# A change to a kernel

A Trainium2 kernel in Tile. Each change is traced through the code before it is run; then its result is given, and at the end why.

## The inputs

From the reference program:

~~~python
kernel_name = 'mk_adaln_ffn_d2_seqx_r4_6b55d6'
~~~

The reference program's inputs, by name, type and shape:

~~~text
x: float32 [16, 256, 512]
cond_2048: float32 [16, 512]
L0_cond_rms_weight: float32 [512]
L0_cond_Wk: float32 [512, 512]
L0_cond_Wo: float32 [512, 512]
L0_cond_ln_gamma: float32 [512]
L0_cond_ln_beta: float32 [512]
L0_ffn_w1: float32 [2048, 512]
L0_ffn_w2: float32 [2048, 512]
L0_ffn_w3: float32 [512, 2048]
L1_ffn_Wr: float32 [512, 8]
L1_ffn_We: float32 [8, 512, 512]
L1_ffn_be: float32 [8, 512]
~~~

## The kernel

This version passes the check below.

~~~python
from contextlib import ExitStack
import numpy as np
import concourse.bass as bass
import concourse.tile as tile
from concourse import mybir
from concourse._compat import with_exitstack
from concourse.bass_types import dram_disjoint_views
F32 = mybir.dt.float32
BF16 = mybir.dt.bfloat16
I32 = mybir.dt.int32
U32 = mybir.dt.uint32
F8 = mybir.dt.float8e4
ET = mybir.EngineType
AF = mybir.ActivationFunctionType
ALU = mybir.AluOpType
AX = mybir.AxisListType
P = 128
MAGIC = 12582912.0
BIG = 3.0e38
TOP = 2
PH = 8
NBLK = 8
FAR = 1.0e6
LATE = PH
@with_exitstack
def adaln_ffn_kernel(ctx: ExitStack, tc: tile.TileContext, t: dict, out: bass.AP):
    nc = tc.nc
    x = t["x"]
    NB, _, _, C = x.shape
    B, NT = t["batch_of"].shape[1], NB * P * PH
    S = NT // B
    KC = C // P
    FF = t["w1T"].shape[1]
    KF = FF // P
    NF = FF // 512
    NE = t["We"].shape[0]
    RB = B // NB
    UR = P // RB
    UA = S // NBLK // PH
    AB = P // UA
    GC = P // PH
    NG = C // GC
    TAPS = t["cond"].shape[0]
    LAGS = TAPS // PH + 1
    assert UR * RB == P and S == UR * PH and AB * UA == P and TAPS % PH == 0
    x_v = x
    out_v = out[0:NT, :].rearrange("(n u p) c -> n u p c", u=P, p=PH)
    ROW = C + 3
    UPDATES = range(1, NB + 1)
    NS = TOP * NT // P + NE - 1
    RS = NT + P
    const = ctx.enter_context(tc.tile_pool(name="const", bufs=1))
    small = ctx.enter_context(tc.tile_pool(name="small", bufs=2))
    xp = ctx.enter_context(tc.tile_pool(name="xp", bufs=2))
    first_c = tc.alloc_tile_pool(name="first_c", bufs=1, side="right")
    work = tc.alloc_tile_pool(name="work", bufs=2, side="right")
    dram = ctx.enter_context(tc.tile_pool(name="dram", bufs=1, space=bass.MemoryType.DRAM))
    ps_mm = ctx.enter_context(tc.tile_pool(name="ps_mm", bufs=4, space=bass.MemoryType.PSUM))
    ps_o = ctx.enter_context(tc.tile_pool(name="ps_o", bufs=1, space=bass.MemoryType.PSUM))
    ps_t = ctx.enter_context(tc.tile_pool(name="ps_t", bufs=2, space=bass.MemoryType.PSUM))
    ps_c = ctx.enter_context(tc.tile_pool(name="ps_c", bufs=1, space=bass.MemoryType.PSUM))
    def psum(pool, shape, dtype=F32):
        return pool.tile(shape, dtype, name="acc_ps", tag="ps")
    sync = mybir.DependencyInfo(mybir.DependencyClass.Sync, mybir.DependencyReason.DATA)
    in_turn = mybir.DependencyInfo(mybir.DependencyClass.NoSync, mybir.DependencyReason.DATA)
    def given(pool, name, shape, engine):
        it = pool.tile(shape, F32, name=name)
        engine.dma_start(out=it, in_=t[name])
        return it
    ident = given(const, "ident", [P, P], nc.sync)
    ident16 = const.tile([P, P], BF16, name="ident16")
    nc.vector.tensor_copy(ident16, ident)
    ones = const.tile([P, P], F32, name="ones")
    nc.vector.memset(ones, 1.0)
    neg_half = const.tile([P, 2], F32, name="neg_half")
    nc.vector.memset(neg_half, -0.5)
    neg_magic = const.tile([P, 1], F32, name="neg_magic")
    nc.vector.memset(neg_magic, -MAGIC)
    w1q = first_c.tile([P, KC, FF], F8, name="w1q")
    w2q = first_c.tile([P, KC, FF], F8, name="w2q")
    w3q = first_c.tile([P, KF, C], F8, name="w3q")
    wm = [const.tile([P, 1], F32, name=f"wm{i}") for i in range(3)]
    gamma = first_c.tile([P, C], F32, name="gamma")
    beta = first_c.tile([P, C], F32, name="beta")
    def inv_sqrt(y, a):
        return nc.gpsimd.tensor_tensor(y, a, neg_half[: a.shape[0], : a.shape[1]], ALU.pow)
    proj_d = dram.tile([B, C], F32, name="proj_d")
    routed = nc.dram_tensor("routed", (NE * RS + P, ROW), F32, kind="Internal").ap()
    to_read, *rv = dram_disjoint_views(routed[:, :], TOP * PH * NB + NE + 2)
    rv = iter(rv)
    routings = []
    out_x1, *add_v = dram_disjoint_views(out, 1 + 2 * NS)
    add_v = iter(add_v)
    stored = []
    X = [None] * NB
    def load_x(n, engine):
        X[n] = xp.tile([P, PH, C], F32, tag="x", name="xt")
        for p in range(0, PH, 2):
            engine.dma_start(out=X[n][:, p : p + 2, :], in_=x_v[n][:, p : p + 2, :])
    cond = tc.alloc_tile_pool(name="cond", bufs=1)
    load_x(0, nc.sync)
    wk = cond.tile([P, KC, C], F32, name="wk")
    nc.sync.dma_start(out=wk, in_=t["WkT"].rearrange("(k p) f -> p k f", p=P))
    blk = given(cond, "blk", [P, t["blk"].shape[1]], nc.scalar)
    rms_c = given(cond, "rms_c", [P, KC], nc.scalar)
    query_c = given(cond, "query_c", [P, KC], nc.scalar)
    batch_of = given(cond, "batch_of", [P, B], nc.scalar)
    wo = cond.tile([P, KC, C], F32, name="wo")
    minus_half = cond.tile([1, AB * (NB - 1)], F32, name="minus_half")
    nc.gpsimd.memset(minus_half, -0.5)
    nc.gpsimd.tensor_tensor(minus_half[:, 0:1], ones[0:1, 0:1], neg_half[0:1, 0:1], ALU.pow)
    nc.gpsimd.memset(minus_half[:, 0:1], -0.5)
    big = tc.alloc_tile_pool(name="big", bufs=2)
    def order_behind(late, *early):
        for it in early:
            tc.add_manual_dep(late.ins, it.ins.name, in_turn, reason="an engine's order")
    class Weight:
        def __init__(self, i, name, wq, by_rows):
            self.i, self.wq, self.by_rows = i, wq, by_rows
            self.width = wq.shape[1] * wq.shape[2]
            self.st = big.tile(list(wq.shape), F32, tag="big", name="st")
            self.part = small.tile([P, 4], F32, tag="part", bufs=3, name="part")
            src = t[name].rearrange("(k p) f -> p k f", p=P)
            for c in range(4):
                nc.sync.dma_start(out=self.chunk(self.st, c), in_=self.chunk(src, c))
            self.acts = {}
        def chunk(self, it, c):
            if self.by_rows:
                return it[:, bass.ts(c, it.shape[1] // 4), :]
            return it[:, :, bass.ts(c, it.shape[2] // 4)]
        def sums(self, on_vector=()):
            for c in range(4):
                chunk, part = self.chunk(self.st, c), self.part[:, c : c + 1]
                if c in on_vector:
                    nc.vector.tensor_reduce(part, chunk, AX.XY, ALU.add, apply_absolute_value=True)
                else:
                    junk = work.tile([P, 4, 512], BF16, tag="hq", name="junk")
                    self.acts[c] = nc.scalar.activation(junk, chunk, AF.Abs, accum_out=part)
            tot_ps = psum(ps_t, [P, 4])
            nc.tensor.matmul(tot_ps, lhsT=ones, rhs=self.part, start=True, stop=True)
            tot = small.tile([P, 1], F32, tag="s1", bufs=3)
            nc.vector.tensor_reduce(tot, tot_ps, AX.X, ALU.add)
            nc.vector.tensor_scalar(wm[self.i], tot, 1.0 / (P * self.width), 1e-5, ALU.mult, ALU.max)
            self.scale = const.tile([P, 1], F32, name=f"wscale{self.i}")
            nc.vector.reciprocal(self.scale, wm[self.i])
        def quantise(self, c, *behind):
            s = self.chunk(self.st, c)
            d = nc.vector.tensor_scalar(s, s, self.scale, 1.0, ALU.mult, ALU.min)
            order_behind(d, *behind)
            nc.vector.tensor_scalar(s, s, -1.0, MAGIC, ALU.max, ALU.add)
            nc.scalar.activation(
                self.chunk(self.wq, c), s, AF.Identity, bias=neg_magic, saturate=False
            )
    marks, pb_ps = {}, []
    pbs = [None] * NB
    def phase_sum(engine, xs, less_urgent=False):
        it = cond.tile([P, C], F32, tag="phase_sum", bufs=NB - 1, name="phase_sum")
        for ps in (range(1, PH // 2), range(PH // 2, PH)):
            for p in ps:
                a = engine.tensor_tensor(it, xs[:, 0, :] if p == 1 else it, xs[:, p, :], ALU.add)
                if less_urgent and p == ps[0]:
                    order_behind(a, last_small[-1])
            yield it
    def attention(n0, n1, sums):
        R = (n1 - n0) * AB
        b0, nb = n0 * RB, (n1 - n0) * RB
        spans = [blk[:, AB * (NB - 2 - i) : AB * (NB - 2 - i) + R] for i in range(n1 - n0)]
        ends = [{"start": i == 0, "stop": i == n1 - n0 - 1} for i in range(n1 - n0)]
        brT_ps = psum(ps_t, [P, KC, R])
        for k in range(KC):
            for xs, mark, end in zip(sums, spans, ends):
                nc.tensor.matmul(brT_ps[:, k, :], lhsT=xs[:, bass.ts(k, P)], rhs=mark, **end)
        brT = cond.tile([P, KC, R], F32, tag="brT")
        nc.vector.tensor_copy(brT, brT_ps)
        yield
        kT_ps = psum(ps_c, [P, KC, R])
        for f in range(KC):
            for k in range(KC):
                nc.tensor.matmul(
                    kT_ps[:, f, :], lhsT=wk[:, k, bass.ts(f, P)], rhs=brT[:, k, :],
                    start=(k == 0), stop=(k == KC - 1),
                )
        sq = cond.tile([P, KC, R], F32, tag="sq")
        nc.scalar.activation(sq, kT_ps, AF.Square)
        kT = cond.tile([P, KC, R], F32, tag="kT")
        nc.vector.tensor_copy(kT, kT_ps)
        yield
        br_ps = psum(ps_o, [R, C])
        for xs, mark, end in zip(sums, spans, ends):
            nc.tensor.matmul(br_ps, lhsT=mark, rhs=xs, **end)
        br = cond.tile([R, C], F32, tag="br")
        nc.scalar.copy(br, br_ps)
        row_ps = psum(ps_t, [1, 2, R])
        for f in range(KC):
            nc.tensor.matmul(
                row_ps[:, 0, :], lhsT=ones[:, 0:1], rhs=sq[:, f, :], start=(f == 0), stop=(f == KC - 1)
            )
        for f in range(KC):
            nc.tensor.matmul(
                row_ps[:, 1, :], lhsT=wq[:, f : f + 1], rhs=kT[:, f, :], start=(f == 0), stop=(f == KC - 1)
            )
        krms = cond.tile([1, R], F32, tag="krms")
        nc.vector.tensor_scalar(krms, row_ps[:, 0, :], 1.0 / C, 1e-6, ALU.mult, ALU.add)
        nc.gpsimd.tensor_tensor(krms, krms, minus_half[:, 0:R], ALU.pow)
        yield
        rows = [1, nb, NBLK]
        row = cond.tile(rows, F32, tag="row")
        nc.vector.tensor_tensor(row.rearrange("o b n -> o (b n)"), row_ps[:, 1, :], krms, ALU.mult)
        rmax = cond.tile([1, nb, 1], F32, tag="rmax")
        nc.vector.tensor_reduce(rmax, row, AX.X, ALU.max)
        nc.vector.tensor_tensor(row, row, rmax.broadcast_to(rows), ALU.subtract)
        rexp = cond.tile(rows, F32, tag="rexp")
        marks["exp", n0] = nc.scalar.activation(rexp, row, AF.Exp)
        rsum = cond.tile([1, nb, 1], F32, tag="rsum")
        nc.vector.tensor_reduce(rsum, rexp, AX.X, ALU.add)
        nc.vector.reciprocal(rsum, rsum)
        attn = cond.tile(rows, F32, tag="attn")
        nc.vector.tensor_tensor(attn, rexp, rsum.broadcast_to(rows), ALU.mult)
        yield
        col_ps = psum(ps_t, [R, 1])
        nc.tensor.matmul(
            col_ps, lhsT=attn.rearrange("o b n -> o (b n)"), rhs=ones[0:1, 0:1], start=True, stop=True
        )
        col = small.tile([R, 1], F32, tag="s1", bufs=3)
        nc.vector.tensor_copy(col, col_ps)
        amat = cond.tile([R, nb], F32, tag="amat")
        nc.vector.tensor_scalar(amat, batch_of[:R, :nb], col, None, ALU.mult)
        att_ps = psum(ps_t, [P, KC, nb])
        for k in range(KC):
            nc.tensor.matmul(
                att_ps[:, k, :], lhsT=br[:, bass.ts(k, P)], rhs=amat, start=True, stop=True
            )
        if n0 == 0:
            each = [P, KC, UR, nb]
            att = cond.tile(each, F32, tag="att_each")
            nc.vector.tensor_copy(att, att_ps.unsqueeze(2).broadcast_to(each))
            att = att.rearrange("p k u b -> p k (u b)")
        else:
            att = cond.tile([P, KC, nb], F32, tag="att")
            nc.vector.tensor_copy(att, att_ps)
        yield
        proj_ps = psum(ps_c, [att.shape[2], C])
        for k in range(KC):
            nc.tensor.matmul(
                proj_ps, lhsT=att[:, k, :], rhs=wo[:, k, :], start=(k == 0), stop=(k == KC - 1)
            )
        if n0 == 0:
            pbs[0] = work.tile([P, C], F32, tag="pb", bufs=1, name="pb")
            marks["pb"] = nc.scalar.copy(pbs[0], proj_ps)
            pb_ps.append(proj_ps)
        else:
            proj = cond.tile([nb, C], F32, tag="proj")
            nc.vector.tensor_copy(proj, proj_ps)
            nc.sync.dma_start(out=proj_d[b0 : b0 + nb, :], in_=proj)
        yield
    last_small = []
    def quant_scale(ss, mx, width, n):
        ms = small.tile([P, n], F32, tag=f"ms{n}")
        nc.gpsimd.tensor_scalar(ms, ss, 1.0 / width, 1e-6, ALU.mult, ALU.add)
        r = small.tile([P, n], F32, tag=f"r{n}")
        last_small.append(inv_sqrt(r, ms))
        am = small.tile([P, n], F32, tag=f"am{n}")
        nc.vector.tensor_tensor(am, mx, r, ALU.mult)
        dq = small.tile([P, n], F32, tag=f"dq{n}")
        nc.vector.tensor_scalar(dq, am, 1e-5, 1.0 / 127.0, ALU.max, ALU.mult)
        iq = small.tile([P, n], F32, tag=f"iq{n}")
        nc.vector.reciprocal(iq, dq)
        sc = small.tile([P, n], F32, tag=f"sc{n}")
        nc.vector.tensor_tensor(sc, iq, r, ALU.mult)
        return sc, dq
    norm = {}
    qTs = {}
    hs, hqs, hqTs, c3s = {}, {}, {}, {}
    def layernorm(i):
        n, p0 = divmod(2 * i, PH)
        if p0 == 0 and n > 0:
            pbs[n] = work.tile([P, C], F32, tag="pb", bufs=1, name="pb")
            for r in range(RB):
                nc.sync.dma_start(
                    out=pbs[n][r:P:RB, :], in_=proj_d[n * RB + r].partition_broadcast(UR)
                )
        xt = X[n][:, p0 : p0 + 2, :]
        y = work.tile([P, 2, C], F32, tag="y", bufs=1)
        st = small.tile([P, 2, 6], F32, tag="bn")
        mv = small.tile([P, 2, 2], F32, tag="mv")
        for j in range(2):
            adder = nc.vector if i == 0 else nc.gpsimd
            adder.tensor_tensor(y[:, j, :], xt[:, j, :], pbs[n] if i else pb_ps[0], ALU.add)
            nc.vector.bn_stats(st[:, j, :], y[:, j, :])
            marks["stats", i] = nc.vector.bn_aggr(mv[:, j, :], st[:, j, :])
        ve = small.tile([P, 2], F32, tag="ve")
        nc.gpsimd.tensor_scalar(ve, mv[:, :, 1], 1e-6, 1.0, ALU.add, ALU.mult)
        rstd = small.tile([P, 2], F32, tag="rstd")
        inv_sqrt(rstd, ve)
        q = work.tile([P, 2, C], BF16, tag="q", bufs=1)
        ss = small.tile([P, 2], F32, tag="ss")
        for j in range(2):
            yj = y[:, j, :]
            nc.vector.scalar_tensor_tensor(yj, yj, mv[:, j, 0:1], gamma, ALU.subtract, ALU.mult)
            nc.vector.scalar_tensor_tensor(yj, yj, rstd[:, j : j + 1], beta, ALU.mult, ALU.add)
            nc.scalar.activation(q[:, j, :], yj, AF.Square, accum_out=ss[:, j : j + 1])
        mx = small.tile([P, 2], F32, tag="mx")
        marks["max", i] = nc.vector.tensor_reduce(mx, y, AX.X, ALU.max, apply_absolute_value=True)
        sc, dq = quant_scale(ss, mx, C, 2)
        for j in range(2):
            yj = y[:, j, :]
            nc.vector.tensor_scalar(yj, yj, sc[:, j : j + 1], MAGIC, ALU.mult, ALU.add)
        nc.scalar.activation(q, y, AF.Identity, bias=neg_magic)
        norm[i] = [q, dq]
    def turn_q(i):
        q, dq = norm[i]
        qT_ps = psum(ps_t, [P, KC, 2 * P], BF16)
        for k in range(KC):
            for j in range(2):
                nc.tensor.transpose(qT_ps[:, k, bass.ts(j, P)], q[:, j, bass.ts(k, P)], ident16)
        qTs[i] = work.tile([P, KC, 2 * P], BF16, tag="qT", name="qT")
        nc.scalar.copy(qTs[i], qT_ps)
        for w in range(2):
            c = small.tile([P, 2], F32, tag=f"c{w}", name="c")
            nc.vector.tensor_scalar(c, dq, wm[w], None, ALU.mult)
            norm[i].append(c)
    def glu(m, f):
        i, j = divmod(m, 2)
        if f == 0:
            hs[m] = work.tile([P, FF], F32, tag="h", name="h")
        c1, c2 = norm[i][2:]
        acc = []
        for wq in (w1q, w2q):
            acc.append(psum(ps_mm, [P, 512]))
            for k in range(KC):
                nc.tensor.matmul(
                    acc[-1], lhsT=qTs[i][:, k, bass.ts(j, P)], rhs=wq[:, k, bass.ts(f, 512)],
                    start=(k == 0), stop=(k == KC - 1),
                )
        h = hs[m][:, bass.ts(f, 512)]
        nc.scalar.activation(h, acc[0], AF.Silu, scale=c1[:, j : j + 1])
        nc.vector.scalar_tensor_tensor(h, acc[1], c2[:, j : j + 1], h, ALU.mult, ALU.mult)
    def quant_h(m):
        h = hs.pop(m)
        hq = hqs[m] = work.tile([P, FF], BF16, tag="hq", name="hq")
        hss = small.tile([P, 1], F32, tag="hss")
        nc.scalar.activation(hq, h, AF.Square, accum_out=hss)
        hmx = small.tile([P, 1], F32, tag="hmx")
        nc.vector.tensor_reduce(hmx, h, AX.X, ALU.max, apply_absolute_value=True)
        hsc, hdq = quant_scale(hss, hmx, FF, 1)
        c3s[m] = small.tile([P, 1], F32, tag="c3", bufs=3, name="c3")
        nc.vector.tensor_tensor(c3s[m], hdq, wm[2], ALU.mult)
        nc.vector.tensor_scalar(h, h, hsc, MAGIC, ALU.mult, ALU.add)
        nc.scalar.activation(hq, h, AF.Identity, bias=neg_magic)
    def turn_h(m):
        hq = hqs.pop(m)
        half = KF // 2
        hqTs[m] = []
        for hf in range(2):
            hT_ps = psum(ps_t, [P, half, P], BF16)
            for k in range(half):
                nc.tensor.transpose(hT_ps[:, k, :], hq[:, bass.ts(hf * half + k, P)], ident16)
            hqT = work.tile([P, half, P], BF16, tag="hqT", name="hqT")
            nc.scalar.copy(hqT, hT_ps)
            hqTs[m].append(hqT)
    def down(m):
        n, p = divmod(m, PH)
        half = KF // 2
        hqT = hqTs.pop(m)
        o_ps = psum(ps_o, [P, C])
        for k in range(KF):
            nc.tensor.matmul(
                o_ps, lhsT=hqT[k // half][:, k % half, :], rhs=w3q[:, k, :],
                start=(k == 0), stop=(k == KF - 1),
            )
        xj = X[n][:, p, :]
        nc.vector.scalar_tensor_tensor(xj, o_ps, c3s.pop(m), xj, ALU.mult, ALU.add)
        if p % 2:
            stored.append(nc.sync.dma_start(out=out_x1_v[n][:, p - 1 : p + 1, :], in_=X[n][:, p - 1 : p + 1, :]))
    out_x1_v = out_x1[0:NT, :].rearrange("(n u p) c -> n u p c", u=P, p=PH)
    NM = NB * PH
    STEPS, AHEAD = 6 * PH, 6 + 2
    def ffn():
        for m in range(NM + 2):
            for f in range(NF):
                if m < NM:
                    glu(m, f)
                yield
                if f == 0:
                    if m >= 2:
                        down(m - 2)
                    yield
                if f == 1 and m % 2 == 0 and m // 2 + 1 < NM // 2:
                    layernorm(m // 2 + 1)
            if 0 < m <= NM:
                turn_h(m - 1)
            if m < NM:
                quant_h(m)
            if m % 2 and m // 2 + 1 < NM // 2:
                turn_q(m // 2 + 1)
            yield
    weights = [Weight(0, "w1T", w1q, False)]
    nc.sync.dma_start(out=wo, in_=t["WoT"].rearrange("(k p) f -> p k f", p=P))
    nc.sync.dma_start(out=gamma, in_=t["ln_g"].partition_broadcast(P))
    nc.sync.dma_start(out=beta, in_=t["ln_b"].partition_broadcast(P))
    weights.append(Weight(1, "w2T", w2q, False))
    load_x(1, nc.sync)
    wq = cond.tile([P, KC], F32, name="wq")
    nc.vector.tensor_tensor(wq, rms_c, query_c, ALU.mult)
    with tc.high_priority():
        for _ in attention(0, 1, [[*phase_sum(nc.vector, X[0])][-1]]):
            pass
        layernorm(0)
    weights[0].sums(on_vector=(1, 2))
    order_behind(marks["exp", 0], weights[0].acts[3])
    weights[1].sums()
    order_behind(weights[1].acts[0], marks["exp", 0])
    for c in range(4):
        weights[0].quantise(c, *([marks["stats", 0]] if c >= 2 else []))
    turn_q(0)
    for c in range(4):
        weights[1].quantise(c, marks["max", 0])
    weights.append(Weight(2, "w3T", w3q, True))
    weights[2].sums(on_vector=(1, 3))
    for c in range(4):
        weights[2].quantise(c)
    later = big.tile([P, NB - 2, PH, C], F32, tag="big", name="later")
    for n in range(2, NB):
        for p in range(0, PH, 4):
            nc.sync.dma_start(out=later[:, n - 2, p : p + 4, :], in_=x_v[n][:, p : p + 4, :])
    def later_attention():
        sums = []
        for xs in (X[1], *(later[:, i] for i in range(NB - 2))):
            for it in phase_sum(nc.gpsimd, xs, True):
                yield
            sums.append(it)
        yield from attention(1, NB, sums)
    def together(*streams):
        todo = [[0, n, it] for n, it in streams]
        while todo:
            t = min(todo, key=lambda t: t[0] / t[1])
            t[0] += 1
            if next(t[2], StopIteration) is StopIteration:
                todo.remove(t)
    def part(it, n):
        for _ in range(n):
            if next(it, StopIteration) is StopIteration:
                return
            yield
    first_layer = ffn()
    together((STEPS + AHEAD, part(first_layer, STEPS + AHEAD)), (17, later_attention()))
    big.release()
    cond.release()
    last = ctx.enter_context(tc.tile_pool(name="last", bufs=1))
    we = last.tile([P, NE, KC, C], F32, name="we")
    for e in range(NE):
        nc.gpsimd.dma_start(out=we[:, e], in_=t["We"][e].rearrange("(k p) f -> p k f", p=P))
    wr = last.tile([P, KC, NE], F32, name="wr")
    nc.sync.dma_start(out=wr, in_=t["Wr"].rearrange("(k p) e -> p k e", p=P))
    descend = given(last, "descend", [P, NE], nc.sync)
    before = given(last, "before", [P, P], nc.sync)
    ids = given(last, "ids", [P, NT // P], nc.sync)
    region = given(last, "region", [P, NE], nc.sync)
    index = given(last, "index", [P, NE], nc.sync)
    part_no = given(last, "part_no", [P, 2 + LATE], nc.sync)
    table = last.tile([P, 3], F32, name="table")
    def empty_rows(pool):
        it = pool.tile([P, ROW], F32, tag="y", bufs=1, name="empty")
        nc.gpsimd.memset(it, 0.0)
        nc.gpsimd.memset(it[:, C : C + TOP], FAR)
        return it
    empty = empty_rows(work)
    routings.append(nc.scalar.dma_start(out=next(rv)[NE * RS : NE * RS + P, :], in_=empty))
    for i in range(LATE):
        nc.scalar.dma_start(out=out_x1[NT + P * i : NT + P * (i + 1), :], in_=empty[:, 0:C])
    conv_p = ctx.enter_context(tc.tile_pool(name="conv_p", bufs=2))
    moe = ctx.enter_context(tc.tile_pool(name="moe", bufs=2))
    tabp = ctx.enter_context(tc.tile_pool(name="tabp", bufs=1))
    G4 = 4
    HALO = (LAGS - 1) * RB
    haloed = [conv_p.tile([P, G4, HALO + P], F32, name=f"xT{i}", bufs=1) for i in range(2)]
    for xT in haloed:
        nc.gpsimd.memset(xT[:, :, 0:HALO], 0.0)
    def conv(n, banks):
        got = {}
        grouped = X[n].rearrange("p a (j g) -> p g (a j)", g=NG)
        def turn(c):
            xT_ps = psum(ps_t, [P, G4, P])
            for g in range(G4):
                nc.tensor.transpose(xT_ps[:, g, :], grouped[:, c * G4 + g, :], ident)
            xT = haloed[c % 2]
            nc.scalar.copy(xT[:, :, HALO:], xT_ps)
            taps = []
            for g in range(c * G4, (c + 1) * G4):
                taps.append(conv_p.tile([P, LAGS, P], F32, tag="taps", bufs=5, name="taps"))
                nc.sync.dma_start(out=taps[-1], in_=t["toep"][:, g])
            got[c] = xT, taps
        turn(0)
        yield
        for c in range(NG // G4):
            if c + 1 < NG // G4:
                turn(c + 1)
            xT, taps = got.pop(c)
            cv_ps = psum(banks, [P, G4, P])
            for g in range(G4):
                for lag in range(LAGS):
                    at = HALO - RB * lag
                    nc.tensor.matmul(
                        cv_ps[:, g, :], lhsT=xT[:, g, at : at + P], rhs=taps[g][:, lag, :],
                        start=(lag == 0), stop=(lag == LAGS - 1),
                    )
            nc.vector.tensor_copy(grouped[:, c * G4 : (c + 1) * G4, :], cv_ps)
            yield
    CONV_STEPS = 1 + NG // G4
    full = [P, PH, NE]
    both = [P, TOP, PH, NE]
    def top(v, sel):
        m = small.tile([P, PH, 1], F32, tag="m")
        nc.vector.tensor_reduce(m, v, AX.X, ALU.max)
        eq = tabp.tile(full, F32, tag="eq")
        nc.vector.tensor_tensor(eq, v, m.broadcast_to(full), ALU.is_equal)
        nc.vector.tensor_tensor(eq, eq, descend.unsqueeze(1).broadcast_to(full), ALU.mult)
        lead = small.tile([P, PH, 1], F32, tag="lead")
        nc.vector.tensor_reduce(lead, eq, AX.X, ALU.max)
        nc.vector.tensor_tensor(sel, eq, lead.broadcast_to(full), ALU.is_equal)
        return m
    state = {"next": region, "full": None, "listed": None}
    def route(n, pool, pays):
        cv = X[n]
        lg_ps = psum(ps_o, full)
        cvTs = {}
        def turn(p):
            cT_ps = psum(ps_t, [P, KC, P])
            for k in range(KC):
                nc.tensor.transpose(cT_ps[:, k, :], cv[:, p, bass.ts(k, P)], ident)
            cvTs[p] = moe.tile([P, KC, P], F32, tag="xT", name="cvT")
            nc.scalar.copy(cvTs[p], cT_ps)
        turn(0)
        yield
        for p in range(PH):
            if p + 1 < PH:
                turn(p + 1)
            cvT = cvTs.pop(p)
            for k in range(KC):
                nc.tensor.matmul(
                    lg_ps[:, p, :], lhsT=cvT[:, k, :], rhs=wr[:, k, :], start=(k == 0), stop=(k == KC - 1)
                )
            yield
        lg = tabp.tile(full, F32, tag="lg")
        nc.vector.tensor_copy(lg, lg_ps)
        sel = tabp.tile(both, F32, tag="sel")
        m1 = top(lg, sel[:, 0])
        nc.vector.scalar_tensor_tensor(lg, sel[:, 0], -BIG, lg, ALU.mult, ALU.add)
        m2 = top(lg, sel[:, 1])
        dm = small.tile([P, PH, 1], F32, tag="dm")
        nc.vector.tensor_tensor(dm, m1, m2, ALU.subtract)
        th = small.tile([P, PH], F32, tag="th")
        nc.scalar.activation(th, dm.rearrange("p j o -> p (j o)"), AF.Tanh, scale=0.5)
        ends = tabp.tile([P, TOP, PH, 3], F32, tag="ends")
        nc.vector.tensor_scalar(ends[:, 0, :, 2], th, 0.5, 0.5, ALU.mult, ALU.add)
        nc.vector.tensor_scalar(ends[:, 1, :, 2], th, -0.5, 0.5, ALU.mult, ALU.add)
        nc.gpsimd.memset(ends[:, :, :, 0:2], FAR)
        for i in range(TOP):
            nc.gpsimd.tensor_copy(ends[:, i, :, i], ids[:, n * PH : (n + 1) * PH])
        picked = tabp.tile(full, F32, tag="picked")
        nc.vector.tensor_tensor(picked, sel[:, 0], sel[:, 1], ALU.add)
        sums = picked
        for d in (1, 2, 4):
            nxt = tabp.tile(full, F32, tag=f"sums{d % 4}")
            nc.vector.tensor_copy(nxt[:, 0:d], sums[:, 0:d])
            nc.vector.tensor_tensor(nxt[:, d:PH], sums[:, d:PH], sums[:, 0 : PH - d], ALU.add)
            sums = nxt
        mine = sums[:, PH - 1, :]
        rk_ps = psum(ps_o, [P, 2, NE])
        nc.tensor.matmul(rk_ps[:, 0, :], lhsT=before, rhs=mine, start=True, stop=True)
        nc.tensor.matmul(rk_ps[:, 1, :], lhsT=ones, rhs=mine, start=True, stop=True)
        base = state["next"]
        at = tabp.tile([P, NE], F32, tag="at")
        nc.vector.tensor_tensor(at, rk_ps[:, 0, :], base, ALU.add)
        nxt = state["next"] = small.tile([P, NE], F32, tag="next", name="nxt")
        nc.vector.tensor_tensor(nxt, rk_ps[:, 1, :], base, ALU.add)
        nc.vector.tensor_tensor(sums, sums, picked, ALU.subtract)
        nc.vector.tensor_tensor(sums, sums, at.unsqueeze(1).broadcast_to(full), ALU.add)
        nc.vector.tensor_tensor(sel, sel, sums.unsqueeze(1).broadcast_to(both), ALU.mult)
        slot = tabp.tile([P, TOP, PH], U32, tag="slot")
        with nc.allow_low_precision(reason="whole numbers below 2**24"):
            nc.vector.tensor_reduce(slot, sel, AX.X, ALU.add)
        yield
        for p in range(PH):
            for i in range(TOP):
                pay = pool.tile([P, ROW], F32, tag="pay", bufs=pays, name="pay")
                nc.scalar.activation(pay[:, 0:C], cv[:, p, :], AF.Identity, scale=ends[:, i, p, 2:3])
                nc.gpsimd.tensor_copy(pay[:, C:ROW], ends[:, i, p, :])
                routings.append(nc.gpsimd.indirect_dma_start(
                    out=next(rv), out_offset=bass.IndirectOffsetOnAxis(ap=slot[:, i, p : p + 1], axis=0),
                    in_=pay[:, :], in_offset=None,
                ))
            yield
    ROUTE_STEPS = 1 + PH + 1 + PH
    nc.vector.memset(table, 0.0)
    def append(n, first):
        end = tabp.tile([P, NE], F32, tag="t_end", bufs=2)
        start = state["listed"]
        if start is None:
            start = tabp.tile([P, 1], F32, tag="t_zero")
            nc.vector.memset(start, 0.0)
        nc.vector.tensor_tensor_scan(end, ones[:, 0:NE], n, start, ALU.mult, ALU.add)
        beg = tabp.tile([P, NE], F32, tag="t_beg")
        nc.vector.tensor_tensor(beg, end, n, ALU.subtract)
        state["listed"] = end[:, NE - 1 : NE]
        gt = tabp.tile([P, NE], F32, tag="t_gt")
        nc.vector.tensor_scalar(gt, end, part_no[:, 0:1], None, ALU.is_gt)
        hit = tabp.tile([P, NE], F32, tag="t_hit")
        nc.vector.scalar_tensor_tensor(hit, beg, part_no[:, 0:1], gt, ALU.is_le, ALU.mult)
        off = tabp.tile([P, NE], F32, tag="t_off")
        nc.vector.scalar_tensor_tensor(off, beg, -float(P), first, ALU.mult, ALU.add)
        nc.vector.tensor_scalar(off, off, part_no[:, 1:2], None, ALU.add)
        new = tabp.tile([P, 3], F32, tag="t_new")
        hit3 = tabp.tile([P, 3, NE], F32, tag="t_hit3")
        nc.vector.tensor_tensor(hit3[:, 0], hit, off, ALU.mult)
        nc.vector.tensor_tensor(hit3[:, 1], hit, index, ALU.mult)
        nc.vector.tensor_copy(hit3[:, 2], hit)
        nc.vector.tensor_reduce(new, hit3, AX.X, ALU.add)
        nc.vector.tensor_tensor(table, table, new, ALU.add)
    def update(final):
        filled = tabp.tile([P, NE], F32, tag="t_filled")
        nc.vector.tensor_tensor(filled, state["next"], region, ALU.subtract)
        if final:
            behind_i = tabp.tile([P, NE], I32, tag="t_behind")
            nc.vector.tensor_copy(behind_i, state["next"])
        low = tabp.tile([P, NE], F32, tag="t_low")
        nc.vector.tensor_scalar(low, filled, 1.0 / P, -0.5 + 0.5 / P, ALU.mult, ALU.add)
        nc.vector.tensor_scalar(low, low, MAGIC, None, ALU.add)
        tiles = tabp.tile([P, NE], F32, tag="t_tiles", bufs=2)
        nc.vector.tensor_scalar(tiles, low, -MAGIC, None, ALU.add)
        n, first = tiles, region
        if state["full"] is not None:
            n = tabp.tile([P, NE], F32, tag="t_n")
            nc.vector.tensor_tensor(n, tiles, state["full"], ALU.subtract)
            first = tabp.tile([P, NE], F32, tag="t_first")
            nc.vector.scalar_tensor_tensor(first, state["full"], float(P), region, ALU.mult, ALU.add)
        append(n, first)
        state["full"] = tiles
        if final:
            empty = empty_rows(tail)
            for e in range(NE):
                r = nc.values_load(
                    behind_i[0:1, e : e + 1], engines=[ET.SP], min_val=0, max_val=NE * RS - P,
                    skip_runtime_bounds_check_because="no region has more than NT rows filled",
                )
                routings.append(nc.sync.dma_start(out=next(rv)[bass.ds(r, P), :], in_=empty))
            some = tabp.tile([P, NE], F32, tag="t_some")
            nc.vector.tensor_scalar(some, filled, 1.0 / P, None, ALU.mult)
            nc.vector.tensor_tensor(some, some, tiles, ALU.is_gt)
            first = tabp.tile([P, NE], F32, tag="t_first")
            nc.vector.scalar_tensor_tensor(first, tiles, float(P), region, ALU.mult, ALU.add)
            append(some, first)
            none = tabp.tile([P, 1], F32, tag="t_none")
            nc.vector.tensor_scalar(none, table[:, 2:3], -1.0, 1.0, ALU.mult, ALU.add)
            nc.vector.scalar_tensor_tensor(
                table[:, 0:1], none, float(NE * RS), table[:, 0:1], ALU.mult, ALU.add
            )
        rhs = tabp.tile([P, 2, NS], F32, tag="t_rhs", name="rhs")
        for i in range(2):
            nc.vector.tensor_scalar(rhs[:, i, :], ident[:, 0:NS], table[:, i : i + 1], None, ALU.mult)
        sp_ps = psum(ps_o, [P, 2, NS])
        nc.tensor.matmul(
            sp_ps.rearrange("p a s -> p (a s)"), lhsT=ones, rhs=rhs.rearrange("p a s -> p (a s)"),
            start=True, stop=True,
        )
        tab = tabp.tile([P, 2, NS], I32, tag="t_tab", bufs=2)
        nc.vector.tensor_copy(tab, sp_ps)
        return tab
    class Adds:
        def __init__(self):
            self.before, self.turn = [], []
        def next(self, *after):
            self.before, self.turn = [*self.turn, *after], []
        def __call__(self, view, ye, idx):
            d = nc.gpsimd.indirect_dma_start(
                out=view, out_offset=bass.IndirectOffsetOnAxis(ap=idx, axis=0),
                in_=ye, in_offset=None, compute_op=ALU.add,
            )
            for it in self.before:
                tc.add_manual_dep(d.ins, it.ins.name, sync, reason="turns of adding to the output's rows")
            self.turn.append(d)
    adds = Adds()
    def experts(s0, s1, tab, rows_in, written, pool, ahead, results, late=False):
        why = "the table holds rows and experts of its own making"
        pool = pools[pool]
        got = {}
        held = []
        def load(s):
            xg = pool.tile([P, ROW], F32, tag="xg", bufs=ahead, name="xg")
            r = nc.values_load(
                tab[0:1, 0, s : s + 1], engines=[ET.SP], min_val=0, max_val=NE * RS,
                skip_runtime_bounds_check_because=why,
            )
            d = nc.sync.dma_start(out=xg, in_=to_read[bass.ds(r, P), :])
            for it in written:
                tc.add_manual_dep(d.ins, it.ins.name, sync, reason="the rows of full tiles are there")
            got[s] = [xg]
        def turn(s):
            xg = got[s].pop(0)
            xT_ps = psum(ps_t, [P, KC, P])
            for k in range(KC):
                nc.tensor.transpose(xT_ps[:, k, :], xg[:, bass.ts(k, P)], ident)
            xT = moe.tile([P, KC, P], F32, tag="xT", name="xT")
            nc.scalar.copy(xT, xT_ps)
            ends = small.tile([P, 3], F32, tag="xe", bufs=3, name="xe")
            nc.vector.tensor_copy(ends, xg[:, C:ROW])
            oi = small.tile([P, TOP], U32, tag="oi", bufs=2 * LATE + 3, name="oi")
            spare = part_no[:, 2 + s % LATE : 3 + s % LATE]
            if late:
                nc.vector.tensor_scalar(oi, ends[:, 0:TOP], spare, None, ALU.min)
            else:
                nc.vector.scalar_tensor_tensor(
                    oi[:, 0:1], ends[:, 0:1], spare, ends[:, 1:2], ALU.min, ALU.min
                )
            got[s] += [xT, ends, oi]
        def load_bias(s):
            e = nc.values_load(
                tab[0:1, 1, s : s + 1], engines=[ET.SP], min_val=0, max_val=NE - 1,
                skip_runtime_bounds_check_because=why,
            )
            bias = moe.tile([P, C], F32, tag="bias", bufs=2, name="bias")
            nc.sync.dma_start(
                out=bias, in_=t["be"][bass.ds(e, 1), :].rearrange("o c -> (o c)").partition_broadcast(P)
            )
            got[s].append(bias)
        for s in range(s0, min(s0 + ahead, s1)):
            load(s)
        turn(s0)
        yield
        late_y = None
        for s in range(s0, s1):
            if s + ahead < s1:
                load(s + ahead)
            if biases is None:
                load_bias(s)
            if s + 1 < s1:
                turn(s + 1)
            yield
            xT, ends, oi, *bias = got.pop(s)
            e = nc.values_load(
                tab[0:1, 1, s : s + 1], engines=[ET.PE], min_val=0, max_val=NE - 1,
                skip_runtime_bounds_check_because=why,
            )
            e_ps = psum(ps_mm, [P, C])
            for k in range(KC):
                last_mm = nc.tensor.matmul(
                    e_ps, lhsT=xT[:, k, :], rhs=we[:, bass.ds(e, 1), k, :].rearrange("p o f -> p (o f)"),
                    start=(k == 0), stop=(k == KC - 1),
                )
                if k == 1:
                    yield
            if late:
                if (s - s0) % PH == 0:
                    late_y = xp.tile([P, PH, C], F32, tag="x", name="late_y")
                ye = late_y[:, (s - s0) % PH, :]
            else:
                ye = pool.tile([P, C], F32, tag="ye", bufs=results, name="ye")
            if biases is None:
                bias = bias[0]
            else:
                e = nc.values_load(
                    tab[0:1, 1, s : s + 1], engines=[ET.DVE], min_val=0, max_val=NE - 1,
                    skip_runtime_bounds_check_because=why,
                )
                bias = biases[:, bass.ds(e, 1), :].rearrange("p o f -> p (o f)")
            nc.vector.scalar_tensor_tensor(ye, bias, ends[:, 2:3], e_ps, ALU.mult, ALU.add)
            held.append((ye, oi))
            if late:
                if (s - s0) % PH == 0:
                    adds.next(*(rows_in if s == s0 else ()))
                adds(next(add_v), ye, oi[:, 0:1])
                if (s - s0) % PH == PH - 1 or s + 1 == s1:
                    adds.next()
                    for y, i in held:
                        adds(next(add_v), y, i[:, 1:2])
                    held.clear()
            else:
                while len(held) > (s + 1 < s1):
                    y, i = held.pop(0)
                    adds.next(last_mm, *rows_in)
                    rows_in = []
                    adds(next(add_v), y, i[:, 0:1])
            yield
    def steps(s0, s1):
        return 1 + 3 * (s1 - s0)
    def behind(n, banks, pool, pays):
        yield from conv(n, banks)
        yield from route(n, pool, pays)
        if n + 2 < NB:
            load_x(n + 2, nc.sync)
    behind_steps = CONV_STEPS + ROUTE_STEPS
    pools = {"moe": moe}
    biases = None
    done = 0
    moe_steps, moe_part = 0, None
    for n in range(1, NB + 1):
        if n < NB:
            streams = [(behind_steps * 2, behind(n - 1, ps_c, conv_p, 2))]
            streams.append((STEPS, part(first_layer, STEPS)))
            if moe_part is not None:
                streams.append((moe_steps, moe_part))
            together(*streams)
        else:
            for _ in first_layer:
                pass
            work.release()
            first_c.release()
            tail = pools["tail"] = ctx.enter_context(tc.tile_pool(name="tail", bufs=1, side="right"))
            biases = tail.tile([P, NE, C], F32, name="biases")
            nc.scalar.dma_start(
                out=biases.rearrange("p e c -> p (e c)"),
                in_=t["be"].rearrange("e c -> (e c)").partition_broadcast(P),
            )
            rest = behind(n - 1, ps_mm, tail, 6)
            head = CONV_STEPS + 1 + PH + 1
            together((head, part(rest, head)), (15, part(moe_part, 15)))
            together((behind_steps - head, rest), (moe_steps - 15, moe_part))
        tab = update(n == NB)
        end = NS if n == NB else TOP * P * PH * n // P - (NE - 1)
        moe_steps = steps(done, end)
        moe_part = experts(
            done, end, tab, list(stored[: PH // 2 * n]), list(routings),
            *(("tail", 6, 8) if n >= NB - 1 else ("moe", 3, 2)), late=n == NB,
        )
        done = end
    for _ in moe_part:
        pass
def _constants(b, s, ne):
    p = np.arange(P)
    nt = b * s
    nb = nt // (P * PH)
    rb = b // nb
    ab = rb * NBLK
    blk = np.zeros((P, ab * (2 * nb - 3)), np.float32)
    blk[p, ab * (nb - 2) + p % rb * NBLK + p // rb // (P // ab)] = 1.0
    batch_of = (p[:, None] // NBLK == np.arange(b)[None, :]).astype(np.float32)
    descend = np.broadcast_to(np.arange(ne, 0, -1, dtype=np.float32), (P, ne))
    e = np.broadcast_to(np.arange(ne, dtype=np.float32), (P, ne))
    n, ph = np.divmod(np.arange(nt // P), PH)
    spare = [nt + P * i + p for i in range(LATE)]
    return {
        "ident": np.eye(P, dtype=np.float32),
        "blk": blk,
        "batch_of": batch_of,
        "descend": descend,
        "before": (p[:, None] < p[None, :]).astype(np.float32),
        "ids": (n[None, :] * P * PH + p[:, None] * PH + ph[None, :]).astype(np.float32),
        "region": e * (nt + P),
        "index": e,
        "part_no": np.stack([p, P * p, *spare], 1).astype(np.float32),
    }
def _toeplitz(taps):
    n, c = taps.shape
    gc = P // PH
    lags = n // PH + 1
    t = np.zeros((PH, gc, c // gc, lags, PH, gc), taps.dtype)
    ch = np.arange(gc)
    for i in range(PH):
        for o in range(PH):
            for lag in range(lags):
                d = PH * lag + o - i
                if 0 <= d < n:
                    t[i, ch, :, lag, o, ch] = taps[n - 1 - d].reshape(gc, c // gc)
    return t.reshape(P, c // gc, lags, P)
def kernel(**inputs):
    import concourse.bacc as bacc
    from concourse.bass_utils import run_bass_kernel_spmd
    a = {k: np.asarray(v) for k, v in inputs.items()}
    x, we = a["x"], a["L1_ffn_We"]
    b, s, c = x.shape
    rb = P * PH // s
    given = {
        "x": x.reshape(b // rb, rb, s // PH, PH, c).transpose(0, 2, 1, 3, 4).reshape(-1, P, PH, c),
        "cond": a["cond_2048"],
        "toep": _toeplitz(a["cond_2048"]),
        "rms_c": a["L0_cond_rms_weight"].reshape(-1, P).T,
        "query_c": a["cond_2048"][1].reshape(-1, P).T,
        "WkT": a["L0_cond_Wk"].T,
        "WoT": a["L0_cond_Wo"].T,
        "ln_g": a["L0_cond_ln_gamma"],
        "ln_b": a["L0_cond_ln_beta"],
        "w1T": a["L0_ffn_w1"].T,
        "w2T": a["L0_ffn_w2"].T,
        "w3T": a["L0_ffn_w3"].T,
        "Wr": a["L1_ffn_Wr"],
        "We": we,
        "be": a["L1_ffn_be"],
        **_constants(b, s, we.shape[0]),
    }
    given = {k: np.ascontiguousarray(v) for k, v in given.items()}
    nc = bacc.Bacc("TRN2", target_bir_lowering=False, num_devices=1)
    t = {
        k: nc.dram_tensor(f"in_{k}", v.shape, mybir.dt.from_np(v.dtype), kind="ExternalInput").ap()
        for k, v in given.items()
    }
    n = b * s
    out = nc.dram_tensor(
        "out_0", (n + LATE * P, c), mybir.dt.from_np(x.dtype), kind="ExternalOutput"
    ).ap()
    with tile.TileContext(nc) as tc:
        adaln_ffn_kernel(tc, t, out)
    r = run_bass_kernel_spmd(nc, [{f"in_{k}": v for k, v in given.items()}], core_ids=[0])
    y = r.results[0]["out_0"][:n].reshape(b // rb, s // PH, rb, PH, c)
    return np.ascontiguousarray(y.transpose(0, 2, 1, 3, 4)).reshape(x.shape)
~~~

## The check

Each version is built for the chip and then run in the instruction-level simulator with its race detector on. The run must end, and the outputs must be finite and agree with the reference within bounds. A version can fail by a data race, a semaphore race, a deadlock, NaN or inf, wrong values, a read of memory that it has not written, or a refusal by the build. The simulator fills memory that was never written with NaN and refuses most reads of bytes that still belong to an earlier tile. Tile gives a tile its slot at its first write; tiles of one tag take their slots in the order in which the code first writes them, while other ready work may be reordered; a deadlock over slots is found when the kernel is built.

## Change 1, to the kernel above

~~~diff
--- before.py
+++ after.py
@@ -123,19 +123,17 @@
             src = t[name].rearrange("(k p) f -> p k f", p=P)
             for c in range(4):
                 nc.sync.dma_start(out=self.chunk(self.st, c), in_=self.chunk(src, c))
-            self.acts = {}
         def chunk(self, it, c):
             if self.by_rows:
                 return it[:, bass.ts(c, it.shape[1] // 4), :]
             return it[:, :, bass.ts(c, it.shape[2] // 4)]
-        def sums(self, on_vector=()):
-            for c in range(4):
-                chunk, part = self.chunk(self.st, c), self.part[:, c : c + 1]
-                if c in on_vector:
-                    nc.vector.tensor_reduce(part, chunk, AX.XY, ALU.add, apply_absolute_value=True)
-                else:
-                    junk = work.tile([P, 4, 512], BF16, tag="hq", name="junk")
-                    self.acts[c] = nc.scalar.activation(junk, chunk, AF.Abs, accum_out=part)
+        def abs_sum(self, c, engine):
+            chunk, part = self.chunk(self.st, c), self.part[:, c : c + 1]
+            if engine is nc.vector:
+                return nc.vector.tensor_reduce(part, chunk, AX.XY, ALU.add, apply_absolute_value=True)
+            junk = work.tile([P, 4, 512], BF16, tag="hq", name="junk")
+            return nc.scalar.activation(junk, chunk, AF.Abs, accum_out=part)
+        def scale_from_sums(self):
             tot_ps = psum(ps_t, [P, 4])
             nc.tensor.matmul(tot_ps, lhsT=ones, rhs=self.part, start=True, stop=True)
             tot = small.tile([P, 1], F32, tag="s1", bufs=3)
@@ -143,6 +141,13 @@
             nc.vector.tensor_scalar(wm[self.i], tot, 1.0 / (P * self.width), 1e-5, ALU.mult, ALU.max)
             self.scale = const.tile([P, 1], F32, name=f"wscale{self.i}")
             nc.vector.reciprocal(self.scale, wm[self.i])
+        def quantise_with_pool(self, c):
+            s = self.chunk(self.st, c)
+            nc.vector.tensor_scalar(s, s, self.scale, MAGIC, ALU.mult, ALU.add)
+            marks["w3"] = nc.gpsimd.tensor_scalar(s, s, MAGIC + 1.0, MAGIC - 1.0, ALU.min, ALU.max)
+            nc.scalar.activation(
+                self.chunk(self.wq, c), s, AF.Identity, bias=neg_magic, saturate=False
+            )
         def quantise(self, c, *behind):
             s = self.chunk(self.st, c)
             d = nc.vector.tensor_scalar(s, s, self.scale, 1.0, ALU.mult, ALU.min)
@@ -159,7 +164,7 @@
             for p in ps:
                 a = engine.tensor_tensor(it, xs[:, 0, :] if p == 1 else it, xs[:, p, :], ALU.add)
                 if less_urgent and p == ps[0]:
-                    order_behind(a, last_small[-1])
+                    order_behind(a, last_small[-1], *([marks["w3"]] if "w3" in marks else []))
             yield it
     def attention(n0, n1, sums):
         R = (n1 - n0) * AB
@@ -176,18 +181,18 @@
         kT_ps = psum(ps_c, [P, KC, R])
         for f in range(KC):
             for k in range(KC):
-                nc.tensor.matmul(
+                last = nc.tensor.matmul(
                     kT_ps[:, f, :], lhsT=wk[:, k, bass.ts(f, P)], rhs=brT[:, k, :],
                     start=(k == 0), stop=(k == KC - 1),
                 )
         sq = cond.tile([P, KC, R], F32, tag="sq")
         nc.scalar.activation(sq, kT_ps, AF.Square)
         kT = cond.tile([P, KC, R], F32, tag="kT")
-        nc.vector.tensor_copy(kT, kT_ps)
+        marks["kT", n0] = nc.vector.tensor_copy(kT, kT_ps)
         yield
         br_ps = psum(ps_o, [R, C])
         for xs, mark, end in zip(sums, spans, ends):
-            nc.tensor.matmul(br_ps, lhsT=mark, rhs=xs, **end)
+            order_behind(nc.tensor.matmul(br_ps, lhsT=mark, rhs=xs, **end), last)
         br = cond.tile([R, C], F32, tag="br")
         nc.scalar.copy(br, br_ps)
         row_ps = psum(ps_t, [1, 2, R])
@@ -200,7 +205,7 @@
                 row_ps[:, 1, :], lhsT=wq[:, f : f + 1], rhs=kT[:, f, :], start=(f == 0), stop=(f == KC - 1)
             )
         krms = cond.tile([1, R], F32, tag="krms")
-        nc.vector.tensor_scalar(krms, row_ps[:, 0, :], 1.0 / C, 1e-6, ALU.mult, ALU.add)
+        marks["krms", n0] = nc.vector.tensor_scalar(krms, row_ps[:, 0, :], 1.0 / C, 1e-6, ALU.mult, ALU.add)
         nc.gpsimd.tensor_tensor(krms, krms, minus_half[:, 0:R], ALU.pow)
         yield
         rows = [1, nb, NBLK]
@@ -333,8 +338,8 @@
                     start=(k == 0), stop=(k == KC - 1),
                 )
         h = hs[m][:, bass.ts(f, 512)]
-        nc.scalar.activation(h, acc[0], AF.Silu, scale=c1[:, j : j + 1])
-        nc.vector.scalar_tensor_tensor(h, acc[1], c2[:, j : j + 1], h, ALU.mult, ALU.mult)
+        marks["silu", m] = nc.scalar.activation(h, acc[0], AF.Silu, scale=c1[:, j : j + 1])
+        marks["glu", m] = nc.vector.scalar_tensor_tensor(h, acc[1], c2[:, j : j + 1], h, ALU.mult, ALU.mult)
     def quant_h(m):
         h = hs.pop(m)
         hq = hqs[m] = work.tile([P, FF], BF16, tag="hq", name="hq")
@@ -343,12 +348,14 @@
         hmx = small.tile([P, 1], F32, tag="hmx")
         nc.vector.tensor_reduce(hmx, h, AX.X, ALU.max, apply_absolute_value=True)
         hsc, hdq = quant_scale(hss, hmx, FF, 1)
-        c3s[m] = small.tile([P, 1], F32, tag="c3", bufs=3, name="c3")
-        nc.vector.tensor_tensor(c3s[m], hdq, wm[2], ALU.mult)
+        c3s[m] = hdq
         nc.vector.tensor_scalar(h, h, hsc, MAGIC, ALU.mult, ALU.add)
         nc.scalar.activation(hq, h, AF.Identity, bias=neg_magic)
     def turn_h(m):
         hq = hqs.pop(m)
+        hdq = c3s[m]
+        c3s[m] = small.tile([P, 1], F32, tag="c3", bufs=3, name="c3")
+        nc.vector.tensor_tensor(c3s[m], hdq, wm[2], ALU.mult)
         half = KF // 2
         hqTs[m] = []
         for hf in range(2):
@@ -402,29 +409,53 @@
     load_x(1, nc.sync)
     wq = cond.tile([P, KC], F32, name="wq")
     nc.vector.tensor_tensor(wq, rms_c, query_c, ALU.mult)
+    w1, w2 = weights
     with tc.high_priority():
-        for _ in attention(0, 1, [[*phase_sum(nc.vector, X[0])][-1]]):
+        sums = [*phase_sum(nc.vector, X[0])][-1]
+        it = attention(0, 1, [sums])
+        next(it)
+        red = w1.abs_sum(1, nc.vector)
+        w1.abs_sum(0, nc.scalar)
+        next(it)
+        order_behind(marks["kT", 0], red)
+        red = w1.abs_sum(2, nc.vector)
+        act = w1.abs_sum(3, nc.scalar)
+        next(it)
+        order_behind(marks["krms", 0], red)
+        next(it)
+        order_behind(marks["exp", 0], act)
+        for _ in it:
             pass
         layernorm(0)
-    weights[0].sums(on_vector=(1, 2))
-    order_behind(marks["exp", 0], weights[0].acts[3])
-    weights[1].sums()
-    order_behind(weights[1].acts[0], marks["exp", 0])
+    w1.scale_from_sums()
     for c in range(4):
-        weights[0].quantise(c, *([marks["stats", 0]] if c >= 2 else []))
+        order_behind(w2.abs_sum(c, nc.scalar), marks["exp", 0])
+    w2.scale_from_sums()
+    for c in range(4):
+        w1.quantise(c, *([marks["stats", 0]] if c >= 2 else []))
     turn_q(0)
     for c in range(4):
-        weights[1].quantise(c, marks["max", 0])
-    weights.append(Weight(2, "w3T", w3q, True))
-    weights[2].sums(on_vector=(1, 3))
-    for c in range(4):
-        weights[2].quantise(c)
+        w2.quantise(c, marks["max", 0])
+    w3 = Weight(2, "w3T", w3q, True)
     later = big.tile([P, NB - 2, PH, C], F32, tag="big", name="later")
     for n in range(2, NB):
         for p in range(0, PH, 4):
             nc.sync.dma_start(out=later[:, n - 2, p : p + 4, :], in_=x_v[n][:, p : p + 4, :])
+    def third_weight():
+        yield
+        yield
+        for c in range(2):
+            order_behind(w3.abs_sum(c, nc.scalar), marks["silu", 0])
+            order_behind(w3.abs_sum(2 + c, nc.vector), marks["glu", 0])
+            yield
+        w3.scale_from_sums()
+        for c in range(4):
+            w3.quantise_with_pool(c)
+        yield
     def later_attention():
         sums = []
+        yield
+        yield
         for xs in (X[1], *(later[:, i] for i in range(NB - 2))):
             for it in phase_sum(nc.gpsimd, xs, True):
                 yield
@@ -443,7 +474,7 @@
                 return
             yield
     first_layer = ffn()
-    together((STEPS + AHEAD, part(first_layer, STEPS + AHEAD)), (17, later_attention()))
+    together((STEPS + AHEAD, part(first_layer, STEPS + AHEAD)), (21, later_attention()), (24, third_weight()))
     big.release()
     cond.release()
     last = ctx.enter_context(tc.tile_pool(name="last", bufs=1))
~~~

### Trace

1. Hunks in order.
   - `Weight.sums` is split into `abs_sum(c, engine)` (tag "hq" junk, one column of `part`) and `scale_from_sums` (`ps_t`, "s1", `wm[i]`, `wscale{i}`); `acts` goes.
   - `quantise_with_pool` is new: DVE, then GpSimd, then ScalarE over one chunk of `st`.
   - `phase_sum` gets a second edge, to `marks["w3"]`.
   - `attention` names its last `kT_ps` matmul `last`, orders the `br_ps` matmuls behind it, and adds marks "kT" and "krms".
   - `glu` records marks "silu" and "glu".
   - The `c3` write moves from `quant_h` to `turn_h`.
   - The opening interleaves w1's sums with `attention(0, 1)`; w3's sums and quantisation become the stream `third_weight`.
   - `together` gets 56, 21 and 24 as its weights.

2. Names. `last` is assigned inside `attention`, so it is local there and does not meet the later pool `last`. The new outer `sums` and `it` are shadowed by locals in `later_attention`, `route`, `phase_sum` and `order_behind`. No printed line still uses `.acts`, `.sums(` or `weights[2]`. The outer `wq` is still the query tile read by `attention`.

3. Is every column of `part` written before the total? For w1, columns 1 and 2 come from DVE and 0 and 3 from ScalarE, all before `w1.scale_from_sums()`. For w2, four ScalarE calls. For w3, c = 0, 1 gives ScalarE columns 0, 1 and DVE columns 2, 3. That is four of four for each weight, so `rhs=self.part` reads no unwritten bytes.

4. Opening edges. `next(it)` stops after brT; `red` on chunk 1 is traced; the next `next` traces the kT copy, and `order_behind(marks["kT", 0], red)` puts a later DVE instruction behind an earlier one. The krms edge is DVE to DVE, the exp edge ScalarE to ScalarE. Could an early member need the late one? `red` needs only w1's DMA; `act` needs that and an "hq" slot, of which there are two, the first freed by chunk 0's own activation. Every edge points forward in code order. The `br_ps` edge is PE to PE, to a matmul already traced.

5. Order of the streams. `together` takes the smallest count/weight, ties to the first in the list. From zero: ffn 1, later 1, third 1, ffn to 3, third 2 (2/24 = .083), later 2 (.095), ffn to 5 (.089), third call 3.
   - ffn steps for m = 0: step 1 `glu(0,0)`, step 3 `glu(0,1)`, step 4 `layernorm(1)` and `glu(0,2)`, step 5 `glu(0,3)`.
   - So at third call 3, `marks["silu", 0]` and `marks["glu", 0]` exist and name f = 3. No key is missing.
   - ffn 6 is `quant_h(0)`; later call 3 begins the sum of X[1]; ffn 7 and 8; third call 4 (c = 1); ffn 9; later call 4; ffn 10; third call 5 at 4/24 = .167, with the scale and four quantisations; ffn 11; later call 5; ffn 12.

6. Is `wm[2]` read before it is written? Outside `scale_from_sums`, its first reader is now `nc.vector.tensor_tensor(c3s[m], hdq, wm[2], ALU.mult)` in `turn_h(0)`, at ffn step 12. Its writer is third call 5, between ffn 10 and 11. In the old place, `quant_h(0)` at step 6 would have come first, so the move of c3 is what makes the order right. `w3q` is first read by `down(0)` at step 14, after all four chunks are traced.

7. `hdq` lives longer: tag "dq1", two slots. `turn_h(m - 1)` precedes `quant_h(m)` in a step, so the reader of hdq(m-1) is traced before hdq(m) is written. "c3" is written later and popped at the same `down`, so three slots suffice.

8. Tag "hq", two slots. First writes run: w3 junk 0 (call 3), hq(0) (step 6), junk 1 (call 4), hq(1) (step 12, after `turn_h(0)`). Can junk 1 wait on something behind hq(0)? Junk 0 frees its slot with its activation and junk 1 takes that one while hq(0) holds the other. hq(1) takes junk 1's slot or hq(0)'s. Junk 0 needs w3's `st`, which needs w1's quantisation finished; neither needs hq(0). No cycle.

9. Tag "big", two slots: w1, w2, w3, later. w3's DMA waits for w1's last reader, later's for w2's. w2's quantisation depends on `marks["max", 0]`, from `layernorm(0)`, not on w3. The sync queue therefore drains, and `big.release()` comes after all streams have ended.

10. PSUM and "s1". w3's `tot_ps` is written and read inside call 5, before `turn_h(0)` asks for `ps_t`; the later attention begins at its call 9, so its `row_ps`, held over a yield, is not open yet. "s1" runs col, tot 1, tot 2, tot 3, col, as before.

11. GpSimd edges. later call 5 orders its sum behind `marks["w3"]`, c = 3's GpSimd op, traced at third call 5. Same engine, earlier in code. Does w3 need a phase sum? Its chain is DMA, the glu(0) marks, sums, scale; the later attention's proj result is not in it. Call 3's sum, traced before the mark exists, takes only the `last_small` edge.

12. Is `proj_d` still written before `layernorm(4)` reads it? The reader is traced at m = 6, step 6·6 + 4 = 40, taken at key 39/56 = .696. Later work calls are 2 blanks, 6 halves, then 6 attention parts; call 14 traces the proj DMA at 13/21 = .619. The write comes first.

13. Arithmetic of `quantise_with_pool`. s·scale + MAGIC rounds to MAGIC plus an integer; `MAGIC + 1.0` and `MAGIC - 1.0` are exact in fp32 (spacing 1 between 2^23 and 2^24). Clamping after rounding equals rounding after clamping at ±1. All operands are SBUF fp32, so GpSimd touches no PSUM, which the Trainium skill's PSUM page forbids it. A `[P,1]` scalar beside an immediate is the form `layernorm` uses too. DVE, GpSimd and ScalarE touch the same chunk, and Tile tracks those accesses with semaphores; the NoSync edges only add order.

14. Weighing. No missing key, unwritten read, slot cycle or wrong operand turned up. The riskiest new access is `wm[2]` in `turn_h(0)`, closed by `w3.scale_from_sums()` at third call 5 before ffn step 12; next is `proj_d`, closed by .619 against .696. What remains is the scheduler's handling of the junk tiles among the hq tiles. The forecast is a pass.

Verdict before the run: it passes the check (chance of passing: 86 in 100).

### Result

The version passed the check.

## Why change 1 passed

A near version read memory that it had not written, or went out of bounds:

~~~text
RuntimeError: Attempt to read data for sbuf tensor wm2_99 (id: 16) accessed memory that's uninitialized
~~~

From that version to this one:

~~~diff
--- before.py
+++ after.py
@@ -145,5 +145,5 @@
             s = self.chunk(self.st, c)
             nc.vector.tensor_scalar(s, s, self.scale, MAGIC, ALU.mult, ALU.add)
-            nc.gpsimd.tensor_scalar(s, s, MAGIC + 1.0, MAGIC - 1.0, ALU.min, ALU.max)
+            marks["w3"] = nc.gpsimd.tensor_scalar(s, s, MAGIC + 1.0, MAGIC - 1.0, ALU.min, ALU.max)
             nc.scalar.activation(
                 self.chunk(self.wq, c), s, AF.Identity, bias=neg_magic, saturate=False
@@ -165,5 +165,5 @@
                 a = engine.tensor_tensor(it, xs[:, 0, :] if p == 1 else it, xs[:, p, :], ALU.add)
                 if less_urgent and p == ps[0]:
-                    order_behind(a, last_small[-1])
+                    order_behind(a, last_small[-1], *([marks["w3"]] if "w3" in marks else []))
             yield it
     def attention(n0, n1, sums):
@@ -349,10 +349,12 @@
         nc.vector.tensor_reduce(hmx, h, AX.X, ALU.max, apply_absolute_value=True)
         hsc, hdq = quant_scale(hss, hmx, FF, 1)
-        c3s[m] = small.tile([P, 1], F32, tag="c3", bufs=3, name="c3")
-        nc.vector.tensor_tensor(c3s[m], hdq, wm[2], ALU.mult)
+        c3s[m] = hdq
         nc.vector.tensor_scalar(h, h, hsc, MAGIC, ALU.mult, ALU.add)
         nc.scalar.activation(hq, h, AF.Identity, bias=neg_magic)
     def turn_h(m):
         hq = hqs.pop(m)
+        hdq = c3s[m]
+        c3s[m] = small.tile([P, 1], F32, tag="c3", bufs=3, name="c3")
+        nc.vector.tensor_tensor(c3s[m], hdq, wm[2], ALU.mult)
         half = KF // 2
         hqTs[m] = []
@@ -453,4 +455,6 @@
     def later_attention():
         sums = []
+        yield
+        yield
         for xs in (X[1], *(later[:, i] for i in range(NB - 2))):
             for it in phase_sum(nc.gpsimd, xs, True):
@@ -471,5 +475,5 @@
             yield
     first_layer = ffn()
-    together((STEPS + AHEAD, part(first_layer, STEPS + AHEAD)), (17, later_attention()), (24, third_weight()))
+    together((STEPS + AHEAD, part(first_layer, STEPS + AHEAD)), (21, later_attention()), (24, third_weight()))
     big.release()
     cond.release()
~~~

The change moves w3's scale into a stream that runs beside the first layer, so `wm[2]` is now written during that layer. The easiest break is a reader of `wm[2]` traced before `w3.scale_from_sums()`. Under the weights 56 and 24, `quant_h(0)` is ffn step 6, taken at 5/56 = .089. The scale is the stream's call 5, taken at 4/24 = .167 between ffn steps 10 and 11.

The line that keeps it right is `nc.vector.tensor_tensor(c3s[m], hdq, wm[2], ALU.mult)` in `turn_h`. `turn_h(0)` is ffn step 12, taken at 11/56 = .196, so Tile sees write, then read.

The near version has that multiply in `quant_h`, and its message names `wm2_99` as uninitialized. The rule follows from the code and the message: dependencies follow traced order, so a read traced before the only write has no write to wait for. The weight 21, the two added `yield`s and the `marks["w3"]` edge do not change ffn's order against the third stream, so they do not bear on this fault.

In the kernel before the change, `weights[2].sums(on_vector=(1, 3))` was traced before any ffn step.

The trace in hindsight. The forecast was right. Step 6 decided it, on the order worked out in step 5; recounting gives the same order: third call 3 after ffn step 5, call 5 between steps 10 and 11, `turn_h(0)` at step 12. Step 12's figures also hold: 13/21 = .619 against 39/56 = .696. The near version's message confirms step 6's remark that the old place would have read first. The pass settles the doubt left open in step 14 about junk tiles among the "hq" tiles, for the build and the simulator; a chip run is not run.

To carry over. When a producer moves into a generator interleaved by weights, compute the step at which it is traced and compare it with the first reader's step. A reader traced earlier must move behind it, as the `wm[2]` multiply did, or the producer must move ahead of the reader.
